# Order of the last unit's semaphore increments on the Vector engine against those of the Pool and Scalar engines in the edge phase

A Trainium2 kernel in raw Bass, reviewed for correctness before it was run.

## The reference

~~~python
import numpy as np
import jax
import jax.numpy as jnp
def _softmax(x, axis=-1):
    return jax.nn.softmax(x, axis=axis)
def _gelu(x):
    return jax.nn.gelu(x, approximate=True)
def _silu(x):
    return jax.nn.silu(x)
def _sigmoid(x):
    return jax.nn.sigmoid(x)
def _layernorm(x, axis=-1, eps=1e-05):
    m = jnp.mean(x, axis=axis, keepdims=True)
    v = jnp.var(x, axis=axis, keepdims=True)
    return (x - m) / jnp.sqrt(v + eps)
def _scatter_add(tgt, idx, src, axis=0):
    return tgt.at[idx].add(src)
def _segment_sum(src, seg, n):
    return jax.ops.segment_sum(src, seg, n)
kernel_name = 'mk_adj_resnorm_d4_adj_r2_e7beaf'
def setup_inputs(seed: int=0):
    np.random.seed(seed)
    _w = jnp.asarray
    def _rec_inputs():
        import jax
        import jax.numpy as jnp
        _gk = jax.random.key(seed)
        x = -0.0005207 + 1.001 * jax.random.normal(jax.random.fold_in(_gk, 1), (64, 128, 128), jnp.float32)
        _a = jax.random.bernoulli(jax.random.fold_in(_gk, 2), 0.015625, (64, 128, 128))
        _a = jnp.logical_or(_a, jnp.swapaxes(_a, -1, -2))
        _a = jnp.logical_or(_a, jnp.eye(128, dtype=bool))
        _af = _a.astype(jnp.float32)
        adj = _af
        _nm = jnp.ones((64, 128), dtype=bool)
        nodemask = _nm
        return (x, adj, nodemask)
    x, adj, nodemask = _rec_inputs()
    def _L0_gnn_setup():
        import jax, jax.numpy as jnp
        import numpy as np
        B, N, F, H = (16, 512, 128, 128)
        key = jax.random.key(seed)
        k1, k2, k3, k4, k5 = jax.random.split(key, 5)
        x = jax.random.normal(k1, (B, N, F), dtype=jnp.float32)
        adjacency = (jax.random.uniform(k2, (B, N, N)) < 0.05).astype(jnp.float32)
        node_mask = jax.random.uniform(k3, (B, N)) < 0.9
        W1 = jax.random.normal(k4, (F, H), dtype=jnp.float32) / np.sqrt(F)
        b1 = jnp.zeros((H,), dtype=jnp.float32)
        W2 = jax.random.normal(k5, (H, F), dtype=jnp.float32) / np.sqrt(H)
        b2 = jnp.zeros((F,), dtype=jnp.float32)
        eps = jnp.zeros((1,), dtype=jnp.float32)
        return {'x': x, 'adjacency': adjacency, 'node_mask': node_mask, 'W1': W1, 'b1': b1, 'W2': W2, 'b2': b2, 'eps': eps}
    _L0_gnn_all = _L0_gnn_setup()
    _L0_gnn_in = {k: v for k, v in _L0_gnn_all.items() if k in ('W1', 'b1', 'W2', 'b2', 'eps')}
    del _L0_gnn_all
    def _L1_gnn_setup():
        import jax, jax.numpy as jnp
        import numpy as np
        key = jax.random.key(seed)
        k1, k2, k3, k4 = jax.random.split(key, 4)
        B, N, D = (8, 1024, 128)
        embeddings = jax.random.normal(k1, (B, N, D), dtype=jnp.float32)
        adjacency_matrix = jax.random.uniform(k2, (B, N, N), dtype=jnp.float32)
        cost_matrix = jax.random.uniform(k3, (B, N, N), dtype=jnp.float32)
        W = jax.random.normal(k4, (D, 2 * D), dtype=jnp.float32) * (1.0 / np.sqrt(2 * D))
        b = jnp.zeros((D,), dtype=jnp.float32)
        return {'embeddings': embeddings, 'adjacency_matrix': adjacency_matrix, 'cost_matrix': cost_matrix, 'W': W, 'b': b}
    _L1_gnn_all = _L1_gnn_setup()
    _L1_gnn_in = {k: v for k, v in _L1_gnn_all.items() if k in ('W', 'b')}
    del _L1_gnn_all
    def _L2_gnn_setup():
        import jax, jax.numpy as jnp
        import numpy as np
        def _normalize_adjacency(adj):
            N = adj.shape[-1]
            adj_self = adj + jnp.eye(N, dtype=adj.dtype)
            rowsum = adj_self.sum(axis=2)
            d_inv_sqrt = rowsum ** (-0.5)
            d_inv_sqrt = jnp.where(jnp.isinf(d_inv_sqrt), 0.0, d_inv_sqrt)
            return adj_self * d_inv_sqrt[:, :, None] * d_inv_sqrt[:, None, :]
        key = jax.random.key(seed)
        k1, k2, k3 = jax.random.split(key, 3)
        B, N, Fin, Fout = (32, 512, 128, 128)
        x = jax.random.normal(k1, (B, N, Fin), dtype=jnp.float32)
        adj = jax.random.uniform(k2, (B, N, N), dtype=jnp.float32)
        limit = float(np.sqrt(6.0 / (Fin + Fout)))
        weight = jax.random.uniform(k3, (Fin, Fout), dtype=jnp.float32, minval=-limit, maxval=limit)
        bias = jnp.zeros((Fout,), dtype=jnp.float32)
        return {'x': x, 'adj': adj, 'weight': weight, 'bias': bias}
    _L2_gnn_all = _L2_gnn_setup()
    _L2_gnn_in = {k: v for k, v in _L2_gnn_all.items() if k in ('weight', 'bias')}
    del _L2_gnn_all
    def _L3_gnn_setup():
        import jax, jax.numpy as jnp
        import numpy as np
        B, S, H, HID = (1, 512, 128, 128)
        LN_EPS = 1e-05
        def _layernorm(y, gamma, beta):
            mu = jnp.mean(y, axis=-1, keepdims=True)
            var = jnp.mean(jnp.square(y - mu), axis=-1, keepdims=True)
            return (y - mu) * jax.lax.rsqrt(var + LN_EPS) * gamma + beta
        key = jax.random.key(seed)
        ks = jax.random.split(key, 8)
        x = jax.random.normal(ks[0], (B, S, H), dtype=jnp.float32)
        adj = jax.random.uniform(ks[1], (B, S, S), dtype=jnp.float32)
        W1 = jax.random.normal(ks[2], (2 * H, HID), dtype=jnp.float32) / np.sqrt(2 * H)
        b1 = jnp.zeros((HID,), dtype=jnp.float32)
        W2 = jax.random.normal(ks[3], (HID, HID), dtype=jnp.float32) / np.sqrt(HID)
        b2 = jnp.zeros((HID,), dtype=jnp.float32)
        gamma = jnp.ones((HID,), dtype=jnp.float32)
        beta = jnp.zeros((HID,), dtype=jnp.float32)
        return {'x': x, 'adj': adj, 'W1': W1, 'b1': b1, 'W2': W2, 'b2': b2, 'gamma': gamma, 'beta': beta}
    _L3_gnn_all = _L3_gnn_setup()
    _L3_gnn_in = {k: v for k, v in _L3_gnn_all.items() if k in ('W1', 'b1', 'W2', 'b2', 'gamma', 'beta')}
    del _L3_gnn_all
    return {'x': x, 'adj': adj, 'nodemask': nodemask, 'L0_gnn_W1': _L0_gnn_in['W1'], 'L0_gnn_b1': _L0_gnn_in['b1'], 'L0_gnn_W2': _L0_gnn_in['W2'], 'L0_gnn_b2': _L0_gnn_in['b2'], 'L0_gnn_eps': _L0_gnn_in['eps'], 'L1_gnn_W': _L1_gnn_in['W'], 'L1_gnn_b': _L1_gnn_in['b'], 'L2_gnn_weight': _L2_gnn_in['weight'], 'L2_gnn_bias': _L2_gnn_in['bias'], 'L3_gnn_W1': _L3_gnn_in['W1'], 'L3_gnn_b1': _L3_gnn_in['b1'], 'L3_gnn_W2': _L3_gnn_in['W2'], 'L3_gnn_b2': _L3_gnn_in['b2'], 'L3_gnn_gamma': _L3_gnn_in['gamma'], 'L3_gnn_beta': _L3_gnn_in['beta']}
def reference(x, adj, nodemask, L0_gnn_W1, L0_gnn_b1, L0_gnn_W2, L0_gnn_b2, L0_gnn_eps, L1_gnn_W, L1_gnn_b, L2_gnn_weight, L2_gnn_bias, L3_gnn_W1, L3_gnn_b1, L3_gnn_W2, L3_gnn_b2, L3_gnn_gamma, L3_gnn_beta):
    import jax
    import jax.numpy as jnp
    def _L0_gnn_ref(x, adjacency, node_mask, W1, b1, W2, b2, eps):
        import jax, jax.numpy as jnp
        import numpy as np
        B, N, F, H = (16, 512, 128, 128)
        x_agg = jnp.einsum('bnf,bnm->bmf', x, adjacency)
        h = (1.0 + eps) * x + x_agg
        y = jnp.maximum(h @ W1 + b1, 0.0) @ W2 + b2
        return jnp.where(node_mask[..., None], y, jnp.zeros((), dtype=y.dtype))
    def _L1_gnn_ref(embeddings, adjacency_matrix, cost_matrix, W, b):
        import jax, jax.numpy as jnp
        import numpy as np
        degree = adjacency_matrix.sum(axis=-1)[:, :, None]
        sum_neighbors = jnp.einsum('bid,bij->bjd', embeddings, cost_matrix) / degree
        concatenated = jnp.concatenate([embeddings, sum_neighbors], axis=-1)
        out = jnp.einsum('bnk,dk->bnd', concatenated, W) + b
        return jax.nn.relu(out)
    def _L2_gnn_ref(x, adj, weight, bias):
        import jax, jax.numpy as jnp
        import numpy as np
        def _normalize_adjacency(adj):
            N = adj.shape[-1]
            adj_self = adj + jnp.eye(N, dtype=adj.dtype)
            rowsum = adj_self.sum(axis=2)
            d_inv_sqrt = rowsum ** (-0.5)
            d_inv_sqrt = jnp.where(jnp.isinf(d_inv_sqrt), 0.0, d_inv_sqrt)
            return adj_self * d_inv_sqrt[:, :, None] * d_inv_sqrt[:, None, :]
        adj_norm = _normalize_adjacency(adj)
        support = jnp.einsum('bni,io->bno', x, weight)
        out = jnp.einsum('bnm,bmo->bno', adj_norm, support) + bias
        return out
    def _L3_gnn_ref(x, adj, W1, b1, W2, b2, gamma, beta):
        import jax, jax.numpy as jnp
        import numpy as np
        B, S, H, HID = (1, 512, 128, 128)
        LN_EPS = 1e-05
        def _layernorm(y, gamma, beta):
            mu = jnp.mean(y, axis=-1, keepdims=True)
            var = jnp.mean(jnp.square(y - mu), axis=-1, keepdims=True)
            return (y - mu) * jax.lax.rsqrt(var + LN_EPS) * gamma + beta
        hi = jnp.einsum('bsh,hk->bsk', x, W1[:H])
        hj = jnp.einsum('bsh,hk->bsk', x, W1[H:])
        h = jax.nn.relu(hi[:, :, None, :] + hj[:, None, :, :] + b1)
        y = jnp.einsum('bijk,kl->bijl', h, W2) + b2
        y = _layernorm(y, gamma, beta)
        out = jnp.einsum('bij,bijh->bih', adj, y)
        return out
    x = _layernorm(x + _L0_gnn_ref(x, adj, nodemask, L0_gnn_W1, L0_gnn_b1, L0_gnn_W2, L0_gnn_b2, L0_gnn_eps), axis=-1)
    x = _layernorm(x + _L1_gnn_ref(x, adj, adj, L1_gnn_W, L1_gnn_b), axis=-1)
    x = _layernorm(x + _L2_gnn_ref(x, adj, L2_gnn_weight, L2_gnn_bias), axis=-1)
    x = _layernorm(x + _L3_gnn_ref(x, adj, L3_gnn_W1, L3_gnn_b1, L3_gnn_W2, L3_gnn_b2, L3_gnn_gamma, L3_gnn_beta), axis=-1)
    return x
_drawn_inputs = setup_inputs
def setup_inputs(seed=0):
    import zlib
    import numpy as np
    out = dict(_drawn_inputs(seed))
    spreads = {'L0_gnn_b1': (0.0, 0.1),
     'L0_gnn_b2': (0.0, 0.1),
     'L1_gnn_b': (0.0, 0.1),
     'L2_gnn_bias': (0.0, 0.1),
     'L3_gnn_b1': (0.0, 0.1),
     'L3_gnn_b2': (0.0, 0.1),
     'L3_gnn_gamma': (1.0, 0.2),
     'L3_gnn_beta': (0.0, 0.1)}
    factors = {}
    for name, (base, spread) in spreads.items():
        noise = np.random.default_rng([zlib.crc32(name.encode()), seed]).standard_normal(out[name].shape)
        drawn = base * np.exp(spread * noise) if base else spread * noise
        out[name] = jnp.asarray(drawn.astype(out[name].dtype))
    for name, factor in factors.items():
        out[name] = (out[name] * factor).astype(out[name].dtype)
    return out
~~~

## The kernel before

This version failed with a semaphore race:

~~~text
SemaphoreRace: SP (I-750) waits for semaphore $242 u_out_ready >= 31, which can be met by Activation (I-3721) (incremented it to 31) and also by DVE (I-5949) (incremented it to 32): on hardware the wait may pass after either.
~~~

Parts that the change does not touch are left out, as marked.

~~~python
import concourse.bass as bass
from concourse import mybir
from contextlib import ExitStack
from functools import partial
P = 128
B = 64
GROUP = 2
GROUPS = B // GROUP
SLOTS = 4
ROUNDS = GROUPS // SLOTS
PERIOD = 24.2
APART = PERIOD / SLOTS
AGES1 = 4
UNITS = GROUPS
PERIOD3 = 16.6
GW = GROUP * P
ELL = 4
CSR = 2
SLOT_W = ELL * P
CSR_W = CSR * P
CAPACITY = CSR_W
CH = 384
TILES = CH // P
ALL_CHUNKS = -(-P * P // CH)
LN_EPS = 1e-5
FRONT = ["L0_W1", "L0_W2", "L0_b2"]
BACK = ["L1_WaT", "L1_WbT", "L2_W", "L3_W1a", "L3_W1b", "L3_W2", "L1_b", "L2_b", "L3_b2", "gamma", "beta"]
COLS = ["L0_b1", "L0_eps", "L3_b1"]
FRONT_W = len(FRONT) * P + len(COLS)
BACK_W = len(BACK) * P
def gnn_stack(nc, x_d, a_d, at_d, mask_d, diag_d, front_d, back_d, a_g, at_g, out_d):
# ... lines 32 to 34 left out
    ALU = mybir.AluOpType
    ACT = mybir.ActivationFunctionType
    AX = mybir.AxisListType
    hh_s = nc.dram_tensor("hh_scratch", (GROUPS, P, GROUP * 2 * P), f32).ap()
    res_s = nc.dram_tensor("res_scratch", (GROUPS, P, GW), f32).ap()
    ot_s = nc.dram_tensor("ot_scratch", (GROUPS, P, GW), bf16).ap()
    ctx = ExitStack()
    with ctx:
        def sb(name, shape, dt=f32):
            return ctx.enter_context(nc.sbuf_tensor(name, shape, dt))
        def sem(name):
            return ctx.enter_context(nc.semaphore(name))
        front = sb("front", [P, FRONT_W])
        back = sb("back", [P, BACK_W])
        C = {n: front[:, i * P:(i + 1) * P] for i, n in enumerate(FRONT)}
# ... lines 50 to 90 left out
        X, AT = slots("X"), slots("AT")
        A = slots("A")
        A0 = slots("A0_")
        AD = slots("AD")
# ... lines 95 to 131 left out
        TE = [sb(f"TE{q}", [P, GROUP, ELL - 1, P], f32r) for q in K2]
# ... lines 133 to 135 left out
        S = [sb(f"S{q}", [P, GROUP, CSR_W], f32r) for q in K2]
        T = [sb(f"T{q}", [P, GROUP, CSR_W], f32r) for q in K2]
        ST = [sb(f"ST{q}", [P, GROUP * CSR, P]) for q in K2]
# ... lines 139 to 164 left out
        bank = [ctx.enter_context(nc.psum_tensor(f"bank{n}", [P, 512], f32)) for n in range(8)]
# ... lines 166 to 177 left out
        COUNTS = GROUP * (P + 1)
# ... lines 179 to 246 left out
        names3 = ["QT_psum", "TE_ready", "Qp_ready", "begun_ready", "S_psum", "S_ready", "V_psum", "T_ready", "ST_psum", "ST_ready",
                  "split_up", "split_done", "hs_ready", "HE0_psum", "HE1_psum", "HC_psum", "hE0_ready", "hE1_ready", "hC_ready",
                  "YE0_psum", "YE1_psum", "YC_psum", "sqE0_ready", "sqE1_ready", "sqC_ready", "ssE0_ready", "ssE1_ready", "ssC_ready",
                  "esd_ready", "erstd_ready", "wE_ready", "ymE0_ready", "ymE1_ready", "yC_ready", "O_psum", "half_done", "accE_ready",
                  "tot_ready", "gout_done", "tout_ready", "ostats_done", "omv_ready", "omean_ready", "ostd_ready", "orstd_done", "oshift_ready", "out_ready"]
        b = {n: sem("u_" + n) for n in names3}
        out_stored = [sem(f"out_stored{q}") for q in K2]
        anames = ["A_loaded", "nz_done", "counted", "cnt_ready", "off_psum", "off_ready", "in_loaded", "res_loaded", "split_up", "split_done",
                  "at_high", "at_rest", "at_middle", "at_split", "rank_done", "shifted", "pos_ready", "begun_ready", "S_psum", "S_ready",
                  "ST_psum", "ST_ready", "V_psum", "T_ready", "T16_ready", "H_psum", "hT_ready", "M_psum", "WS_ready", "Y_psum", "sq_ready",
                  "ssum_ready", "sd_ready", "rstd_done", "yn_ready", "O_psum", "acc_done", "O_ready", "gamma_done", "t_done", "stats_done",
                  "var_ready", "ostd_ready", "orstd_done", "out_ready"]
        a = {n: b[m] for n, m in zip(anames, names3)}
        a["stored"] = sem("graph_stored")
        def after(engine, name, n):
            engine.wait_ge(a[name], UNITS + n)
        SLOT_STORED = ROUNDS * 2 * 16 + 1
# ... lines 264 to 296 left out
        AGES = 4
# ... lines 298 to 340 left out
        def _(sp):
# ... lines 342 to 392 left out
            def next_res(q, u, count):
                if not isinstance(u, int) or u < UNITS - 2:
                    sp.wait_ge(b["tout_ready"], count())
                    load_res(u + 2, q)
            def store(q, u, count):
                sp.wait_ge(b["out_ready"], count())
                sp.dma_start(out_d[bass.ds(u * GROUP, GROUP), :, :].rearrange("g p f -> p g f"), y4[q][:, :, :]).then_inc(out_stored[q], 16)
            dense_stages = [(24.2, next_a), (25.28, next_x), (25.66, next_at), (26.27, keep(ot, ot_s, "ot_ready", ot_stored)),
# ... lines 401 to 410 left out
            with sp.If(fullest > CAPACITY):
# ... lines 412 to 420 left out
                def graph(p, h, g):
# ... lines 422 to 424 left out
                    sp.dma_start(gRES[0][:, h, :], res_s[bass.ds(p, 1), :, h * P:(h + 1) * P].rearrange("o p c -> p (o c)")).then_inc(a["res_loaded"], 16)
                    after(sp, "out_ready", g + 1)
                    sp.dma_start(out_d[bass.ds(g, 1), :, :].rearrange("o p c -> p (o c)"), ay4).then_inc(a["stored"], 16)
                every_graph(sp, graph)
# ... lines 429 to 432 left out
        def _(pool):
# ... lines 434 to 543 left out
            def add_residual(q, u, count):
# ... lines 545 to 547 left out
                pool.wait_ge(b["gout_done"], count())
                wait_past(pool, b["out_ready"], count(2))
                nc.gpsimd.tensor_tensor(tout[q][:, :, :], tot[q][:, :, :], gRES[q][:, :, :], ALU.add).then_inc(b["tout_ready"], 1)
            def weights(q, u, count):
                if at_end(u):
# ... lines 553 to 558 left out
                wait_past(pool, b["yC_ready"], count(2))
                nc.gpsimd.tensor_tensor(wE[q][:, :], erstd[q][:, :], fits[:, bass.ds(u, 1), :].rearrange("p o d -> p (o d)"), ALU.mult).then_inc(b["wE_ready"], 1)
            def out_mean(q, u, count):
                pool.wait_ge(b["omv_ready"], count())
                wait_past(pool, b["oshift_ready"], count(2))
                nc.gpsimd.tensor_tensor(omean[q][:, :], omv[q][:, :, 0], minus[:, :], ALU.mult).then_inc(b["omean_ready"], 1)
            def out_shift(q, u, count):
                pool.wait_ge(b["omean_ready"], count())
                pool.wait_ge(b["orstd_done"], count())
                wait_past(pool, b["out_ready"], count(2))
                nc.gpsimd.tensor_tensor(oshift[q][:, :], omean[q][:, :], orstd[q][:, :], ALU.mult).then_inc(b["oshift_ready"], 1)
            dense_stages = [(3.9, add_scaled), (20.34, add_identity), (20.37, mark_edges), (26.78, find_holes), (28.51, keep_counts), (33.57, negate_mean),
# ... lines 571 to 598 left out
        def _(act):
# ... lines 600 to 704 left out
            def apply_out(q, u, count):
# ... lines 706 to 709 left out
                for g in K2:
                    last = nc.scalar.activation(y4[q][:, g, :], tout[q][:, g, :], ACT.Identity, bias=oshift[q][:, g:g + 1],
                                                scale=orstd[q][:, g:g + 1])
                last.then_inc(b["out_ready"], 1)
            dense_stages = [(6.13, keep_hT), (9.59, relu_u), (18.14, ln_std(0)), (22.88, keep_xT), (25.51, keep_sums), (26.81, keep_p), (29.16, root_rowsum),
                     (32.43, ln_std(1)), (34.71, apply1), (37.63, keep_gT), (44.5, ln_std(2)), (46.32, apply2), (51.26, keep_x3T),
# ... lines 716 to 746 left out
        def _(dve):
# ... lines 748 to 767 left out
                nc.vector.memset(seeds[:, i:i + 1], 0.0).then_inc(counter, 1)
            def edge_tables():
                dve.wait_ge(s_setp, 3)
                dve.wait_ge(s_diag, 16)
                nc.vector.tensor_copy(listed[:, :], listed_i[:, :])
                then(nc.vector.tensor_copy(edge[:, :], edge_i[:, :]))
                nc.vector.tensor_scalar(edge7[:, :], edge[:, 0:CSR_W], 2.0, 2.0 * ELL - 1.0, ALU.mult, ALU.add)
                nc.vector.scalar_tensor_tensor(tq[:, :], tri[:, :], 2.0, ident[:, :], ALU.mult, ALU.add)
                nc.vector.tensor_scalar(flaw[:, 0:B], diag[:, :], 1.0, None, ALU.not_equal).then_inc(s_tables, 1)
            def center(row, matrix, row_out, matrix_out):
                nc.vector.tensor_reduce(b2mean[:, :], row, AX.X, ALU.add)
                then(nc.vector.tensor_reduce(w2mean[:, :], matrix, AX.X, ALU.add))
                nc.vector.tensor_scalar(b2mean[:, :], b2mean[:, :], invp, None, ALU.mult)
                then(nc.vector.tensor_scalar(w2mean[:, :], w2mean[:, :], invp, None, ALU.mult))
                nc.vector.tensor_scalar(row_out, row, b2mean[:, 0:1], None, ALU.subtract)
                then(nc.vector.tensor_scalar(matrix_out, matrix, w2mean[:, 0:1], None, ALU.subtract))
            def center_layer2():
                center(C["L2_b"], C["L2_W"], l2b[:, :], l2w[:, :])
                nc.vector.memset(seeds[:, 11:12], 0.0).then_inc(s_center, 1)
            def center_layer3():
                center(C["L3_b2"], C["L3_W2"], b2c[:, :], w2c[:, :])
            def split_layer3():
                split_bias(b2c[:, :], bias3, ELL, 3)
            dve.wait_ge(s_const, 16)
            dve.wait_ge(s_mask, 16)
            nc.vector.tensor_copy(mask[:, :], mask8[:, :])
            nc.vector.tensor_copy(beta1[:, 0:P], C["beta"])
            split_bias(C["L1_b"], bias1, GROUP, 6)
            center_layer2()
            def layer_norm(layer):
                def ln_stats(k, r, n):
                    dve.wait_ge(s[f"t{layer}_done"], n)
                    for g in range(GROUP):
                        last = nc.vector.bn_stats(stats[layer][k][:, g, :], t[layer][k][:, g, :])
                    last.then_inc(s[f"stats{layer}"], 1)
                def ln_var(k, r, n):
                    dve.wait_ge(s_const, 16)
                    dve.wait_ge(s[f"stats{layer}"], n)
                    for g in range(GROUP):
                        last = nc.vector.bn_aggr(mv[layer][k][:, g, :], stats[layer][k][:, g, :])
                    last.then_inc(s[f"var{layer}"], 1)
                def ln_rstd(k, r, n):
                    dve.wait_ge(s[f"std{layer}"], n)
                    nc.vector.reciprocal(rstd[layer][k][:, :], std[layer][k][:, :]).then_inc(s[f"rstd{layer}"], 1)
                def ln_apply(k, r, n):
                    dve.wait_ge(s[f"rstd{layer}"], n)
                    for g in range(GROUP):
                        last = nc.vector.tensor_scalar(xn[layer][k][:, g, :], t[layer][k][:, g, :], mv[layer][k][:, g, 0:1],
                                                       rstd[layer][k][:, g:g + 1], ALU.subtract, ALU.mult)
                    last.then_inc(s[f"x{layer + 1}_ready"], 1)
                return ln_stats, ln_var, ln_rstd, ln_apply
            def find_flaws(k, r, n):
                dve.wait_ge(at_loaded[k], 16 * r + 16)
                wait_past(dve, s["unlike_done"], n - 2)
                nc.vector.scalar_tensor_tensor(run(unlike[k % 2][:, :, :]), flat(AT[k]), 1.0, flat(AT[k]), ALU.is_equal, ALU.not_equal,
                                               accum_out=flawed[:, bass.ds(SLOTS * r + k, 1)]).then_inc(s["unlike_done"], 1)
            def sum0(k, r, n):
                dve.wait_ge(x_loaded[k], 16 * r + 16)
                dve.wait_ge(s["y_psum"], n)
                for g in range(GROUP):
                    last = nc.vector.scalar_tensor_tensor(t[0][k][:, g, :], y_ps[:, g, :], mask[:, bass.ds(GROUP * (SLOTS * r + k) + g, 1)],
                                                          X[k][:, g, :], ALU.mult, ALU.add)
                last.then_inc(s["t0_done"], 1)
            def degrees(k, r, n):
                dve.wait_ge(s["sums_ready"], n)
                wait_past(dve, s["z_done"], n - SLOTS)
                nc.vector.reciprocal(rdeg[:, k, :], deg[:, k, :]).then_inc(s["rdeg_ready"], 1)
            def inverse_root(k, r, n):
                dve.wait_ge(s["rsq_ready"], n)
                nc.vector.reciprocal(dis0[:, k, :], rsq[:, k, :]).then_inc(s["dis0_done"], 1)
            def sum1a(k, r, n):
                dve.wait_ge(s["rdeg_ready"], n)
                dve.wait_ge(s["q_psum"], n)
                dve.wait_ge(s["p_ready"], n)
                for g in range(GROUP):
                    last = nc.vector.scalar_tensor_tensor(z[k][:, g, :], q_ps[:, g, :], rdeg[:, k, g:g + 1],
                                                          own[k][:, g, :], ALU.mult, ALU.add)
                last.then_inc(s["z_done"], 1)
            def sum1b(k, r, n):
                dve.wait_ge(s["z_done"], n)
                nc.vector.scalar_tensor_tensor(flat(t[1][k]), flat(z[k]), 0.0, flat(xn[0][k]), ALU.max, ALU.add).then_inc(s["t1_done"], 1)
            def sum2(k, r, n):
                dve.wait_ge(s["o_psum"], n)
                dve.wait_ge(s["xb_ready"], n)
                dve.wait_ge(s["dis_ready"], n)
                for g in range(GROUP):
                    last = nc.vector.scalar_tensor_tensor(t[2][k][:, g, :], o_ps[:, g, :], dis[:, k, g:g + 1],
                                                          xb[k][:, g, :], ALU.mult, ALU.add)
                last.then_inc(s["t2_done"], 1)
            stats0, var0, rstd0, apply0 = layer_norm(0)
            stats1, var1, rstd1, _ = layer_norm(1)
            stats2, var2, rstd2, _ = layer_norm(2)
            def cast_counts():
                dve.wait_ge(s["found_ready"], GROUPS)
                dve.wait_ge(s["unlike_done"], GROUPS)
                nc.vector.tensor_copy(flaw[:, B:B + GROUPS], flawed[:, :])
                nc.vector.tensor_scalar(cnt[:, :].rearrange("p (u g) -> p u g", g=GROUP), found[:, :, :], float(ELL), 0.0,
                                        ALU.subtract, ALU.max).then_inc(cnt_ready, 1)
                nc.vector.tensor_tensor(fits[:, :, 0:GROUP * ELL].rearrange("p u (g d) -> p u g d", g=GROUP),
                                        place[:, :].unsqueeze(1).unsqueeze(1).to_broadcast([P, GROUPS, GROUP, ELL]),
                                        found[:, :, :].unsqueeze(3).to_broadcast([P, GROUPS, GROUP, ELL]), ALU.is_lt)
            def fullest_graph():
                dve.wait_ge(count_psum, 1)
                nc.vector.tensor_copy(off[:, :], off_ps)
                nc.vector.tensor_scalar(off2[:, :], off_ps, 2.0, None, ALU.mult).then_inc(off_ready, 1)
                nc.vector.tensor_tensor(fits[:, :, GROUP * ELL:ROWS3].rearrange("p u (g c) -> p u g c", g=GROUP),
                                        listed[:, :].unsqueeze(1).unsqueeze(1).to_broadcast([P, GROUPS, GROUP, CSR]),
                                        graph_ps.rearrange("p (u g) -> p u g", g=GROUP).unsqueeze(3).to_broadcast([P, GROUPS, GROUP, CSR]), ALU.is_lt)
                nc.vector.tensor_reduce(most[0:1, 0:1], graph_ps[0:1, :], AX.X, ALU.max)
                nc.vector.tensor_reduce(most[0:1, 1:2], flaw_ps[0:1, :], AX.X, ALU.max).then_inc(most_done, 1)
                dve.wait_ge(most_done, 1)
                nc.vector.scalar_tensor_tensor(most[0:1, 0:1], most[0:1, 1:2], float(P * P), most[0:1, 0:1], ALU.mult, ALU.add).then_inc(most_done, 1)
                dve.wait_ge(most_done, 2)
                nc.vector.tensor_scalar(most_i[0:1, :], most[0:1, 0:1], float(P * P), 0.0, ALU.min, ALU.max).then_inc(most_ready, 1)
            def spread_last(ap, width=P):
                return ap.unsqueeze(2).to_broadcast([P, ap.shape[1], width])
            def begin(q, u, count):
                if isinstance(u, int) and u == 0:
                    dve.wait_ge(off_ready, 1)
                wait_past(dve, b["ST_psum"], count(2))
                for g in K2:
                    last = nc.vector.tensor_scalar(begun[q][:, g, :], edge[:, 0:CSR_W], off[:, bass.ds(u * GROUP + g, 1)], None, ALU.is_ge)
                last.then_inc(b["begun_ready"], 1)
            def slot_edges(q, u, count):
                dve.wait_ge(b["QT_psum"], count())
                wait_past(dve, b["HE1_psum"], count(2))
                nc.vector.tensor_tensor(TE[q][:, :, :, :], QT_ps.unsqueeze(2).to_broadcast([P, GROUP, ELL - 1, P]),
                                        odd[:, :, :].unsqueeze(1).to_broadcast([P, GROUP, ELL - 1, P]), ALU.is_equal).then_inc(b["TE_ready"], 1)
            def list_edges(q, u, count):
                dve.wait_ge(b["V_psum"], count())
                wait_past(dve, b["HC_psum"], count(2))
                nc.vector.tensor_tensor(T[q][:, :, :], SV_ps, edge7[:, :].unsqueeze(1).to_broadcast([P, GROUP, CSR_W]),
                                        ALU.is_equal).then_inc(b["T_ready"], 1)
            def sums_ell(g):
                def stage(q, u, count):
                    dve.wait_ge(b[f"sqE{g}_ready"], count())
                    wait_past(dve, b["esd_ready"], count(2))
                    nc.vector.tensor_reduce(ssum[q][:, g * ELL:(g + 1) * ELL], sqE[g][:, :, :], AX.X, ALU.add).then_inc(b[f"ssE{g}_ready"], 1)
                return stage
            def sums_csr(q, u, count):
                dve.wait_ge(b["sqC_ready"], count())
                wait_past(dve, b["esd_ready"], count(2))
                nc.vector.tensor_reduce(ssum[q][:, 2 * ELL:ROWS3], sqC[:, :, :], AX.X, ALU.add).then_inc(b["ssC_ready"], 1)
            def invert(q, u, count):
                dve.wait_ge(b["esd_ready"], count())
                wait_past(dve, b["wE_ready"], count(2))
                nc.vector.reciprocal(erstd[q][:, :], esd[q][:, :]).then_inc(b["erstd_ready"], 1)
                if at_end(u):
                    dve.wait_ge(b["erstd_ready"], count())
                    wait_past(dve, b["yC_ready"], count(2))
                    nc.vector.tensor_tensor(wE[q][:, :], erstd[q][:, :], fits[:, u, :], ALU.mult).then_inc(b["wE_ready"], 1)
            def weigh_ell(g):
                def stage(q, u, count):
                    dve.wait_ge(b["wE_ready"], count())
                    wait_past(dve, b["half_done"], count(2))
                    nc.vector.tensor_tensor(ym[q][:, g, :, :], YE_ps[g], spread_last(wE[q][:, g * ELL:(g + 1) * ELL]), ALU.mult).then_inc(b[f"ymE{g}_ready"], 1)
                return stage
            def weigh_csr(q, u, count):
                dve.wait_ge(b["wE_ready"], count())
                wait_past(dve, b["O_psum"], count(2))
                nc.vector.tensor_tensor(yC[q][:, :, :], YC_ps, spread_last(wE[q][:, 2 * ELL:ROWS3]), ALU.mult).then_inc(b["yC_ready"], 1)
            def last_ends(q, u, count):
                dve.wait_ge(b["ymE0_ready"], count())
                dve.wait_ge(b["ymE1_ready"], count())
                dve.wait_ge(b["accE_ready"], count(1))
                nc.vector.tensor_tensor(half[:, :, :, :], ym[q][:, :, 0:2, :], ym[q][:, :, 2:4, :], ALU.add).then_inc(b["half_done"], 1)
                dve.wait_ge(b["half_done"], count())
                nc.vector.tensor_tensor(accE[q][:, :, :], half[:, :, 0, :], half[:, :, 1, :], ALU.add).then_inc(b["accE_ready"], 1)
            def last_sums(q, u, count):
                dve.wait_ge(b["tot_ready"], count())
                nc.vector.tensor_tensor(tot[q][:, :, :], tot[q][:, :, :], C["gamma"].unsqueeze(1).to_broadcast([P, GROUP, P]), ALU.mult).then_inc(b["gout_done"], 1)
                dve.wait_ge(b["gout_done"], count())
                dve.wait_ge(gres_loaded[q], (u - q) * 8 + 16)
                dve.wait_ge(b["out_ready"], count(2))
                nc.vector.tensor_tensor(tout[q][:, :, :], tot[q][:, :, :], gRES[q][:, :, :], ALU.add).then_inc(b["tout_ready"], 1)
            def total(q, u, count):
                if at_end(u):
                    last_ends(q, u, count)
                dve.wait_ge(b["O_psum"], count())
                dve.wait_ge(b["accE_ready"], count())
                wait_past(dve, b["tout_ready"], count(2))
                nc.vector.tensor_tensor(tot[q][:, :, :], O_ps, accE[q][:, :, :], ALU.add).then_inc(b["tot_ready"], 1)
                if at_end(u):
                    last_sums(q, u, count)
            def out_stats(q, u, count):
                dve.wait_ge(b["tout_ready"], count())
                for g in K2:
                    last = nc.vector.bn_stats(ostats[q][:, g, :], tout[q][:, g, :])
                last.then_inc(b["ostats_done"], 1)
            def out_var(q, u, count):
                dve.wait_ge(s_const, 16)
                dve.wait_ge(b["ostats_done"], count())
                wait_past(dve, b["ostd_ready"], count(2))
                wait_past(dve, b["omean_ready"], count(2))
                for g in K2:
                    last = nc.vector.bn_aggr(omv[q][:, g, :], ostats[q][:, g, :])
                last.then_inc(b["omv_ready"], 1)
            def out_rstd(q, u, count):
                dve.wait_ge(b["ostd_ready"], count())
                wait_past(dve, b["out_ready"], count(2))
                nc.vector.reciprocal(orstd[q][:, :], ostd[q][:, :]).then_inc(b["orstd_done"], 1)
                if at_end(u):
                    dve.wait_ge(b["orstd_done"], count())
                    dve.wait_ge(out_stored[q], (u - q) * 8 + 1)
                    for g in K2:
                        last = nc.vector.tensor_scalar(y4[q][:, g, :], tout[q][:, g, :], omv[q][:, g, 0:1], orstd[q][:, g:g + 1], ALU.subtract, ALU.mult)
                    last.then_inc(b["out_ready"], 1)
            dense_stages = [(5.48, find_flaws), (14.94, sum0), (15.62, stats0), (16.57, var0), (19.4, rstd0), (20.43, apply0), (26.49, degrees), (27.21, sum1a),
                     (28.48, sum1b), (30.57, stats1), (31.6, inverse_root), (31.93, var1), (32.89, rstd1), (39.51, sum2),
                     (41.27, stats2), (42.85, var2), (44.78, rstd2)]
            edge_stages = [(T3["beg"], begin), (T3["T"], slot_edges), (T3["T2"], list_edges), (T3["d0"], sums_ell(0)), (T3["d1"], sums_ell(1)), (T3["dc"], sums_csr),
                      (T3["rec"], invert), (T3["x0"], weigh_ell(0)), (T3["x1"], weigh_ell(1)), (T3["yn"], weigh_csr),
                      (T3["tot"], total), (T3["st"], out_stats), (T3["ag"], out_var), (T3["frec"], out_rstd)]
            rounds(dve, dense_stages, between={1: center_layer3, 2: split_layer3, 3: edge_tables}, counted=(1, 2, 3))
            passage(dense_stages, edge_stages, once=[(COUNTED, cast_counts), (COUNTED + 1.2, fullest_graph)])
            units(dve, edge_stages, counted=range(-8, 1))
            dve.wait_ge(most_ready, 1)
            fullest = dve.value_load(most_i[0:1, 0:1], min_val=0, max_val=P * P)
            with dve.If(fullest > CAPACITY):
                nc.vector.tensor_scalar(edge1[:, :], edge[:, :], 1.0, None, ALU.add)
                def mark(n):
                    after(dve, "A_loaded", 16 * n)
                    nc.vector.tensor_scalar(nz[:, :], aA[:, :], 0.0, None, ALU.not_equal).then_inc(a["nz_done"], 1)
                    after(dve, "nz_done", n)
                with dve.Fori(0, B) as g:
                    mark(g + 1)
                    nc.vector.tensor_reduce(cntf[:, bass.ds(g, 1)], nz[:, :], AX.X, ALU.add).then_inc(a["counted"], 1)
                after(dve, "counted", B)
                nc.vector.tensor_copy(cnt[:, :], cntf[:, :]).then_inc(a["cnt_ready"], 1)
                after(dve, "off_psum", 1)
                nc.vector.tensor_copy(off[:, :], aoff_ps).then_inc(a["off_ready"], 1)
                after(dve, "off_ready", 1)
                def graph(p, h, g):
                    mark(g + (B + 1))
                    nc.vector.tensor_copy(goff[:, :], off[:, bass.ds(g, 1)])
                    nc.vector.memset(acc[:, :], 0.0)
                    nc.vector.tensor_tensor_scan(rank[:, :], nz[:, :], zeros[:, :], 0.0, ALU.add, ALU.add).then_inc(a["rank_done"], 1)
                    after(dve, "rank_done", g + 1)
                    nc.vector.scalar_tensor_tensor(pos32[:, :], rank[:, :], goff[:, 0:1], nz[:, :], ALU.add, ALU.mult).then_inc(a["shifted"], 1)
                    with dve.Fori(0, ALL_CHUNKS) as c:
                        n = g * ALL_CHUNKS + c + 1
                        after(dve, "shifted", n + g)
                        nc.vector.tensor_copy(apos, pos32[:, :]).then_inc(a["pos_ready"], 1)
                        nc.vector.tensor_scalar(abegun, edge[:, :], goff[:, 0:1], None, ALU.is_ge).then_inc(a["begun_ready"], 1)
                        after(dve, "V_psum", n)
                        nc.vector.tensor_tensor(aT, aV_ps, edge1[:, :], ALU.is_equal).then_inc(a["T_ready"], 1)
                        after(dve, "T_ready", n)
                        nc.vector.tensor_copy(aT16[:, :], aT.bitcast(f32)).then_inc(a["T16_ready"], 1)
                        after(dve, "M_psum", n)
                        after(dve, "ST_ready", n)
                        nc.vector.tensor_tensor(aWS, aM_ps, aST, ALU.mult).then_inc(a["WS_ready"], 1)
                        after(dve, "sq_ready", n)
                        nc.vector.tensor_reduce(assum, asq, AX.X, ALU.add).then_inc(a["ssum_ready"], 1)
                        after(dve, "sd_ready", n)
                        nc.vector.reciprocal(aerstd, aesd).then_inc(a["rstd_done"], 1)
                        after(dve, "begun_ready", n)
                        nc.vector.tensor_scalar(pos32[:, :], pos32[:, :], float(CH), None, ALU.subtract)
                        nc.vector.tensor_scalar(goff[:, :], goff[:, :], float(CH), None, ALU.subtract).then_inc(a["shifted"], 1)
                        after(dve, "O_psum", n)
                        nc.vector.tensor_tensor(acc[:, :], acc[:, :], aO_ps, ALU.add).then_inc(a["acc_done"], 1)
                        after(dve, "acc_done", n)
                    nc.vector.tensor_copy(aosb, acc[:, :]).then_inc(a["O_ready"], 1)
                    after(dve, "t_done", g + 1)
                    nc.vector.bn_stats(ostats[0][:, 0, :], atout).then_inc(a["stats_done"], 1)
                    dve.wait_ge(s_const, 16)
                    after(dve, "stats_done", g + 1)
                    nc.vector.bn_aggr(omv[0][:, 0, :], ostats[0][:, 0, :]).then_inc(a["var_ready"], 1)
                    after(dve, "ostd_ready", g + 1)
                    nc.vector.reciprocal(orstd[0][:, 0:1], ostd[0][:, 0:1]).then_inc(a["orstd_done"], 1)
                    after(dve, "orstd_done", g + 1)
                    dve.wait_ge(a["stored"], 16 * g + 1)
                    nc.vector.tensor_scalar(ay4, atout, omv[0][:, 0, 0:1], orstd[0][:, 0:1], ALU.subtract, ALU.mult).then_inc(a["out_ready"], 1)
                every_graph(dve, graph)
        @block.tensor
        def _(pe):
            pe.wait_ge(s_front, 16)
            pe.wait_ge(s_setp, 2)
            def products(out, lhs, rhs, done, bias=None):
                if bias is not None:
                    nc.tensor.matmul(out, ones_b[:, :], bias[:, :, :], start=True, stop=False)
                for g in range(GROUP):
                    last = nc.tensor.matmul(out[:, g, :], lhs(g), rhs(g), start=bias is None,
                                            stop=bias is None or g == GROUP - 1)
                last.then_inc(s[done], 1)
            l3_w = back[:, P * BACK.index("L3_W1a"):P * (BACK.index("L3_W1a") + 2)]
            def hidden0(k, r, n):
                pe.wait_ge(s["a0_ready"], n)
                pe.wait_ge(x_loaded[k], 16 * r + 16)
                wait_past(pe, s["rT_ready"], n - 1)
                products(hT_ps, lambda g: X[k][:, g, :], lambda g: A0[k][:, g, :], "hT_psum")
            def mlp0a(k, r, n):
                pe.wait_ge(s["hT_ready"], n)
                nc.tensor.matmul(u_flat, C["L0_W1"], flat(hT0[k]), start=True, stop=True).then_inc(s["u_psum"], 1)
            def count_row(k, r, n):
                wait_past(pe, s["sums_ready"], n - 1)
                pe.wait_ge(at_loaded[k], 16 * r + 16)
                for g in range(GROUP):
                    last = nc.tensor.matmul(sums_ps[:, g, :], AT[k][:, g, :], beta1[:, :], start=True, stop=True)
                last.then_inc(s["sums_psum"], 1)
            def mlp0b(k, r, n):
                if isinstance(r, int) and r == 0:
                    pe.wait_ge(s_bias, 1)
                wait_past(pe, s["t0_done"], n - 1)
                pe.wait_ge(s["rT_ready"], n)
                products(y_ps, lambda g: rT[k][:, g, :], lambda g: C["L0_W2"], "y_psum", bias=bias0)
            def turn1(k, r, n):
                pe.wait_ge(s["x1_ready"], n)
                wait_past(pe, s["xT_ready"], n - 1)
                for g in range(GROUP):
                    nc.tensor.transpose(xT_ps[:, g, 0:P], xn[0][k][:, g, :], ident[:, :])
                    last = nc.tensor.matmul(xT_ps[:, g, P:2 * P], xn[0][k][:, g, :], A[k][:, g, :], start=True, stop=True)
                last.then_inc(s["xT_psum"], 1)
            def project1(k, r, n):
                if isinstance(r, int) and r == 0:
                    pe.wait_ge(s_const, 16)
                    pe.wait_ge(s_bias, 2)
                pe.wait_ge(s["xT_ready"], n)
                wait_past(pe, s["p_ready"], n - 1)
                wait_past(pe, s["z_done"], n - 1)
                products(p_ps, lambda g: xT[k][:, g, 0:P], lambda g: C["L1_WaT"], "p_psum", bias=bias1)
                products(q_ps, lambda g: xT[k][:, g, P:2 * P], lambda g: C["L1_WbT"], "q_psum")
            def aggregate2(k, r, n):
                pe.wait_ge(s["ad_ready"], n)
                pe.wait_ge(s["x2_ready"], n)
                wait_past(pe, s["t2_done"], n - 1)
                products(gT_ps, lambda g: xn[1][k][:, g, :], lambda g: AD[k][:, g, :], "gT_psum")
            def project2(k, r, n):
                if isinstance(r, int) and r == 0:
                    pe.wait_ge(s_center, 1)
                pe.wait_ge(s["gT_ready"], n)
                products(o_ps, lambda g: gT[k][:, g, :], lambda g: l2w[:, :], "o_psum")
            def turn3(k, r, n):
                pe.wait_ge(s["x3_ready"], n)
                wait_past(pe, s["hh_ready"], n - 1)
                for g in range(GROUP):
                    last = nc.tensor.transpose(x3T_ps[:, g, :], xn[2][k][:, g, :], ident[:, :])
                last.then_inc(s["x3T_psum"], 1)
            def project3(k, r, n):
                pe.wait_ge(s["x3T_ready"], n)
                products(hh_ps, lambda g: x3T[k][:, g, :], lambda g: l3_w, "hh_psum")
            def count_graphs():
                pe.wait_ge(s_setp, 3)
                pe.wait_ge(cnt_ready, 1)
                pe.wait_ge(s["sums_ready"], GROUPS)
                nc.tensor.matmul(off_ps, tri[:, :], cnt[:, :], start=True, stop=True)
                nc.tensor.matmul(graph_ps, ones_b[:, :], cnt[:, :], start=True, stop=True)
                nc.tensor.matmul(flaw_ps, ones_b[:, :], flaw[:, :], start=True, stop=True).then_inc(count_psum, 1)
            def indices(q, u, count):
                if isinstance(u, int) and u == 0:
                    pe.wait_ge(s["rT_ready"], GROUPS)
                    pe.wait_ge(s_tables, 1)
                pe.wait_ge(got_loaded[q], (u - q) * 8 + 16)
                wait_past(pe, b["Qp_ready"], count(1))
                nc.tensor.matmul(QT_ps, tq[:, :], gOT[q][:, :, :], start=True, stop=True)
                for g in K2:
# ... lines 1123 to 1252 left out
def kernel(x, adj, nodemask, L0_gnn_W1, L0_gnn_b1, L0_gnn_W2, L0_gnn_b2, L0_gnn_eps, L1_gnn_W, L1_gnn_b,
# ... lines 1254 to 1279 left out
    ap = {n: nc.dram_tensor(n, a.shape, mybir.dt.from_np(a.dtype), kind="ExternalInput").ap() for n, a in arrays.items()}
    out = nc.dram_tensor("out", (B, P, P), mybir.dt.float32, kind="ExternalOutput").ap()
# ... lines 1282 to 1286 left out
~~~

## The change

In the edge phase, six steps of each unit normally run on other engines: the row weights, the two adds of `last_ends`, the gamma multiply and the residual add on Pool, and the final normalisation on the Scalar engine. For the last unit the Vector engine runs them itself, to shorten the tail of the kernel. The change makes the Vector engine wait for the previous unit's count on `wE_ready`, `tout_ready` and `out_ready` before it adds its own increment. Each counter then rises in unit order, whichever engine raises it.

~~~diff
--- before.py
+++ after.py
@@ -914,8 +914,9 @@
                 nc.vector.reciprocal(erstd[q][:, :], esd[q][:, :]).then_inc(b["erstd_ready"], 1)
                 if at_end(u):
                     dve.wait_ge(b["erstd_ready"], count())
                     wait_past(dve, b["yC_ready"], count(2))
+                    dve.wait_ge(b["wE_ready"], count(1))
                     nc.vector.tensor_tensor(wE[q][:, :], erstd[q][:, :], fits[:, u, :], ALU.mult).then_inc(b["wE_ready"], 1)
             def weigh_ell(g):
                 def stage(q, u, count):
                     dve.wait_ge(b["wE_ready"], count())
@@ -934,8 +935,9 @@
                 dve.wait_ge(b["half_done"], count())
                 nc.vector.tensor_tensor(accE[q][:, :, :], half[:, :, 0, :], half[:, :, 1, :], ALU.add).then_inc(b["accE_ready"], 1)
             def last_sums(q, u, count):
                 dve.wait_ge(b["tot_ready"], count())
+                dve.wait_ge(b["tout_ready"], count(1))
                 nc.vector.tensor_tensor(tot[q][:, :, :], tot[q][:, :, :], C["gamma"].unsqueeze(1).to_broadcast([P, GROUP, P]), ALU.mult).then_inc(b["gout_done"], 1)
                 dve.wait_ge(b["gout_done"], count())
                 dve.wait_ge(gres_loaded[q], (u - q) * 8 + 16)
                 dve.wait_ge(b["out_ready"], count(2))
@@ -968,8 +970,9 @@
                 nc.vector.reciprocal(orstd[q][:, :], ostd[q][:, :]).then_inc(b["orstd_done"], 1)
                 if at_end(u):
                     dve.wait_ge(b["orstd_done"], count())
                     dve.wait_ge(out_stored[q], (u - q) * 8 + 1)
+                    dve.wait_ge(b["out_ready"], count(1))
                     for g in K2:
                         last = nc.vector.tensor_scalar(y4[q][:, g, :], tout[q][:, g, :], omv[q][:, g, 0:1], orstd[q][:, g:g + 1], ALU.subtract, ALU.mult)
                     last.then_inc(b["out_ready"], 1)
             dense_stages = [(5.48, find_flaws), (14.94, sum0), (15.62, stats0), (16.57, var0), (19.4, rstd0), (20.43, apply0), (26.49, degrees), (27.21, sum1a),
~~~

## The check

The check is the build for the chip, then a run in the instruction-level simulator with its race detector on. The run must end, and the outputs must be finite and agree with the reference within bounds. The ways it can end:

A. it passes
B. a data race: two accesses to the same memory (SBUF, PSUM or DRAM) that nothing orders, a PSUM bank conflict among them
C. a semaphore race: a wait that different increments can meet, or an increment or clear that is not ordered with a wait and can change what the wait sees
D. deadlock or hang: instructions wait on each other for ever, whether the build finds the cycle, the simulator stops, or the run times out
E. NaN or inf turns up in an output or on the way
F. wrong values: finite, but they differ from the reference by more than the check allows
G. a read of memory that was never written or still holds another tile's data, or an access out of bounds
H. the build refuses the kernel: no space, an operand or instruction that the hardware rules do not allow, or a check of the builder such as low-precision accumulation
I. the chip stops the program with an error

## The review, before the run

**The reported race.** `store` for unit 30 waits for `out_ready` >= 31. The Scalar engine's `apply_out` raises it to 31, and the Vector engine's tail of `out_rstd` raises it for unit 31. Before the change, that tail waited only for its own `orstd_done` and for `out_stored[q]`. For u = 31, q = 1 the latter is 30*8+1 = 241, fifteen earlier stores plus what appears to be a seed of one. Nothing placed it after the Scalar engine's 31st increment.

With `dve.wait_ge(b["out_ready"], count(1))`, which is 31, the increment to 32 follows the increment to 31. SP's wait for 31 therefore always rests on the Scalar engine, and the wait for 32 always on the Vector engine.

**Other counters with two incrementing engines.**
- `wE_ready`: Pool's `weights` for units 0 to 30, then `invert` for unit 31. The new wait for 31 orders them, so `weigh_ell(30)` and `weigh_csr(30)` cannot be released by the increment meant for unit 31.
- `tout_ready`: Pool's `add_residual`, then `last_sums`. The new wait for 31 stands before the gamma multiply.
- `gout_done`: the same wait covers it. Pool reaches `tout_ready` 31 only after `pool.wait_ge(b["gout_done"], count())`, so the Vector engine's 32nd increment follows the 31st.
- `accE_ready`: `last_ends` already waits for `count(1)`.
- `half_done`: its increment for unit 31 follows that same wait. The chain to `accE_ready` 31 should pass through `half_done` 31, though that Pool code is not shown.
- `omean_ready`, `oshift_ready`: Pool alone raises them. `out_mean` and `out_shift` have no `at_end` branch, so both still reach 32.

**Deadlock from the new waits.**
- `out_rstd(31)` is the last edge work on the Vector engine. The Scalar engine's `apply_out(30)` needs `orstd_done` 31, Pool's shift of unit 30 and an old store. All of these depend on Vector work already issued, so no cycle forms.
- `last_sums(31)` waits for Pool's residual add of unit 30. That needs `tot_ready` 31, already issued, and `out_ready` >= 29. The function already waits for `out_ready` >= 30. If `out_stats(30)` precedes `total(31)`, the new wait is already met.
- `invert(31)` waits for `weights(30)`. That needs `erstd_ready` 31 from `invert(30)` and `yC_ready` 29 from `weigh_csr(28)`. The existing wait for `yC_ready` >= 30 already requires `weigh_csr(29)` to come earlier on this engine.
- A cycle would need Pool to hold, ahead of `weights(30)`, something that depends on Vector work after `invert(31)`. The period-ordered stage lists make that unlikely. The Pool stage list is not shown, so this stays an inference.

**Data.** No operand, shape or buffer changes.
- `half` is rewritten only after `accE_ready` 31.
- `y4[1]` is rewritten only after unit 29's store.
- `tout[1]` is rewritten after `out_ready` >= 30.
- Same-engine read-after-write pairs in the tail carry waits (`erstd_ready`, `half_done`, `gout_done`, `orstd_done`).
- The tail's arithmetic matches the ordinary path: weight times `fits`, gamma, residual, then subtract the mean and scale.

**Fallback block.** Every graph must stay within `CAPACITY` = 256 listed edges. Expected excess over four per row is about 1.3 * 128 = 167 per graph, with a spread near 20. The largest of 64 graphs should be about 215, so the block is skipped. The counters it reuses would still start from 32.

**How far the earlier run got.** The report names the Vector engine's increment to 32. That places the simulation at the end of the edge phase, with little code left unexercised.

**Least trusted place.** The three new waits rely on `count(1)` meaning 31 and on unseen Pool and Scalar `at_end` branches returning without an increment. `last_ends` already uses `count(1)` in the same sense, and the reported totals of 31 and 32 confirm the split for `out_ready`.

A 0.83, B 0.03, C 0.06, D 0.04, E 0.005, F 0.02, G 0.005, H 0.005, I 0.005

Forecast: A

## The result

The version passed the check.

## Why

The earlier run decides the main place. It reported that SP's wait `u_out_ready >= 31` could be met by Activation's increment to 31 and also by the Vector engine's increment to 32. The version with three more waits on the Vector engine passes.

**`out_ready`.** Units 0 to 30 are raised by the Scalar engine's `apply_out`, and unit 31 by the tail of `out_rstd`. Before the change, the Vector engine's waits in `out_rstd(31)` on `out_ready` and on the stores reached back only two units:
- `wait_past(dve, b["out_ready"], count(2))` asks for 30.
- `dve.wait_ge(out_stored[q], (u - q) * 8 + 1)` asks for 241, the fifteen earlier stores from `y4[1]` plus one.

The last of those stores belongs to unit 29. Neither covers unit 30, whose `apply_out` writes `y4[0]`. The function's wait for `ostd_ready` 32 rests on code that is not printed; by the report it did not give the order either. Had the Vector engine come first, SP's wait for 31 would have passed on the wrong increment, and the store of unit 30 could have read `y4[0]` before the Scalar engine finished it.

Now `dve.wait_ge(b["out_ready"], count(1))` asks for 31 ahead of the increment to 32. Only the Scalar engine can bring the count to 31, so the two values have one source each.

**`tout_ready`.** Pool's `add_residual` raises it through unit 30, and `last_sums` for unit 31. The new wait stands before the gamma multiply, so it also orders `gout_done`: Pool reaches its 31st `tout_ready` only past its own `pool.wait_ge(b["gout_done"], count())`.

**`wE_ready`.** Pool's `weights` and then `invert(31)` raise it. The new wait for 31 orders them. The existing wait on `yC_ready` reaches only to unit 29 and says nothing of Pool's 31st increment.

**No deadlock.** In `out_rstd(31)` the `orstd_done` increment of unit 30 comes earlier on the Vector engine than the new wait. As far as the printed lines show, `apply_out(30)` can therefore run without anything the Vector engine does afterwards; its own waits are not printed. The add of unit 30 on Pool needs `out_ready` >= 29, and `last_sums(31)` already asked for 30. The passing run confirms that all three waits are met.

**Slips that would have broken it (none of them run).**
- `count()` in place of `count(1)` asks for 32, which only the increment behind that wait can supply. The Vector engine would stop there for ever.
- `count(2)` asks for 30, which `out_stored` already implies, so the reported race would remain.
- The wait placed after `last.then_inc(b["out_ready"], 1)` would not order that increment.

**Not settled.** The earlier report names only `u_out_ready`, and no run shown has just one of the three waits. If `weigh_ell(30)` stands before `invert(31)` in the Vector engine's order, its own wait for `wE_ready` 31 already gave that order. The same holds for `tout_ready` if `out_stats(30)` stands before `total(31)`. That depends on stage times in `T3`, which the printed lines do not fix. Whether the `fullest > CAPACITY` block ran is not shown either; the estimate of about 215 listed edges against 256 suggests it was skipped.

## On a chip

No chip run is shown. The order of the increments rests on explicit waits in the code, so it should hold whichever engine is faster. Actual engine timing, the accuracy of the Scalar engine's tables, and the block under `fullest > CAPACITY`, if these inputs skip it, are left open.

## The review in hindsight

The deciding step was right: "Nothing placed it after the Scalar engine's 31st increment", worked out from 241 = 30*8+1, and then the check that the wait for 31 leaves each value a single source. The search for other counters raised by two engines, and the walk through possible cycles, were the right checks for added waits.

Two statements need a limit. "with little code left unexercised" fits the report as to what had run, but the earlier run shows no comparison of outputs; of the two runs shown, only the passing one checked the values.

For `wE_ready` the review says the new wait keeps `weigh_ell(30)` from being released early. It does not ask whether `weigh_ell(30)` already precedes `invert(31)` on the same engine, though it makes the matching remark for `tout_ready`. Neither point affects the forecast.

## What to carry to other kernels

When the last trip of a loop moves a step to another engine, list every semaphore that step raises, because each now has two incrementing engines. Before the new engine's first increment, make it wait for the old engine's final count, or for another count that implies it, and compute that count with numbers. A wait two units back may be there for a double buffer, but it does not by itself order the increment just before. Then check that the awaited count can be reached without anything behind the new wait.
